# A change to a kernel

A Trainium2 kernel in raw Bass. Each change is traced through the code before it is run; then its result is given, and at the end why.

## The inputs

From the reference program:

~~~python
kernel_name = 'mk_early_fusion_d1_tok_img768_r4_2cabc1'
~~~

The reference program's inputs, by name, type and shape:

~~~text
x: float32 [8, 3, 96, 96]
txt: float32 [8, 512, 192]
L0_tok_W: float32 [192, 768]
L0_tok_b: float32 [192]
L0_attn_Wq: float32 [192, 192]
L0_attn_Wk: float32 [192, 192]
L0_attn_Wv: float32 [192, 192]
L0_attn_Wo: float32 [192, 192]
L0_attn_gammas: float32 [3]
L0_attn_gn_weight: float32 [192]
L0_attn_gn_bias: float32 [192]
L0_ffn_router_w: float32 [16, 192]
L0_ffn_w1: float32 [192, 3072]
L0_ffn_w2: float32 [3072, 192]
~~~

## The kernel

This version passes the check below. Parts that the changes do not touch are left out, as marked.

~~~python
import math
from contextlib import ExitStack
import concourse.bass as bass
from concourse import mybir
F32 = mybir.dt.float32
F32R = mybir.dt.float32r
ALU = mybir.AluOpType
ACT = mybir.ActivationFunctionType
AX = mybir.AxisListType
P = 128
B = 8
D = 192
IMG = 36
TXT = 512
L = IMG + TXT
NT = -(-L // P)
LAST = L - (NT - 1) * P
HALF = L // 2
H = 3
HD = D // H
KT = 6
EPS = 1e-5
NEG = -3.0e38
SUMS = 64
KEY_LAST = SUMS + NT - 1
LX = (NT - 1) * P + KEY_LAST
WIDTH = [LX - I * P for I in range(NT)]
OFF = [sum(WIDTH[:I]) for I in range(NT)]
PW = sum(WIDTH)
E = 16
# ... lines 31 to 42 left out
FROM = [sum(WIDTHS[:t]) for t in range(NTT)]
SEG = 4
U_BANK = 3
# ... lines 46 to 48 left out
def rows(I):
    return P if I < NT - 1 else LAST
def width(t):
    return WIDTHS[t]
def down_banks(t):
# ... lines 54 to 59 stand in the diff
    ctx = ExitStack()
    staging = ExitStack()
# ... lines 62 to 65 left out
    with ctx:
# ... lines 67 to 83 left out
        ident = sb("ident", [P, P])
        ct = sb("ct", [E, TW])
        ps = ctx.enter_context(nc.psum_tensor("ps", [P, 8, 512], F32))
        psf = ps[:, :, :].rearrange("p b n -> p (b n)")
# ... lines 88 to 100 left out
        both = overlay(
            [("decay", [P, H, L], F32), ("xn", [P, NT, 256], F32),
             ("xa_hi", [P, LX], F32R), ("xa_lo", [P, LX], F32R), ("xb", [P, LX], F32R),
             ("q01_hi", [P, L], F32R), ("q01_lo", [P, L], F32R), ("k01_hi", [P, L], F32R), ("k01_lo", [P, L], F32R),
             ("q2", [P, L], F32R), ("k2_hi", [P, L], F32R), ("k2_lo", [P, L], F32R),
             ("sc0", [P, PW], F32), ("sc1", [P, PW], F32), ("pr1", [P, PW], F32)],
# ... lines 107 to 109 left out
        decay, xn, xa_hi, xa_lo, xb, q01_hi, q01_lo, k01_hi, k01_lo, q2, k2_hi, k2_lo, sc0, sc1, pr1 = both[0]
        w2_hi, w2_lo, w2_r, *others = both[1]
        sc = [sc0, sc1]
# ... lines 113 to 115 left out
        pt = sb("pt", [P, 4, 512])
        x2_0 = sb("x2_0", [P, 3, TW], F32R)
        (pr0,), (x2_1,) = overlay([("pr0", [P, PW], F32)], [("x2_1", [P, 3, TW], F32R)])
        pr, x2 = [pr0, pr1], [x2_0, x2_1]
        (ot,), (out_a, out_r) = overlay([("ot", [P, 2, L], F32)], [("out_a", [P, TW], F32), ("out_r", [P, TW], F32)])
# ... lines 121 to 128 left out
        y01_hi, y01_lo, y2 = y[:, 0, :], y[:, 1, :], y[:, 2, :]
        st6, mv, veps = sb("st6", [P, NT, 6]), sb("mv", [P, NT, 2]), sb("veps", [P, NT])
# ... lines 131 to 140 left out
        gst, gmv, gtot = sb("gst", [P, 2, 12]), sb("gmv", [P, 2, 2]), sb("gtot", [P, 2, 2])
# ... lines 142 to 149 left out
        comb_dram = nc.dram_tensor("comb_dram", [E, TOKENS], F32).ap()
        h_dram = nc.dram_tensor("h_dram", [TOKENS, D], F32).ap()
# ... lines 152 to 158 left out
        ln1_var, ln1_rstd, ln1_normed, xn_ready = sem("ln1_var"), sem("ln1_rstd"), sem("ln1_normed"), sem("xn_ready")
        ln2_rstd, ln2_normed = sem("ln2_rstd"), sem("ln2_normed")
        xt_done, xt_ext, xt_hi, xt_lo = sem("xt_done"), sem("xt_ext"), sem("xt_hi"), sem("xt_lo")
        qk_done, qk_hi, qk_lo = sem("qk_done"), sem("qk_hi"), sem("qk_lo")
        v_done, v_copied = sem("v_done"), sem("v_copied")
        s_done, decayed, nm_ready = sem("s_done"), sem("decayed"), sem("nm_ready")
        exp_done, den_ready, probs_ready = sem("exp_done"), sem("den_ready"), sem("probs_ready")
        probs_scaled = sem("probs_scaled")
        pt_done, pt_copied = sem("pt_done"), sem("pt_copied")
        o_done, o_copied = sem("o_done"), sem("o_copied")
        gn_part, gn_sum, gn_var = sem("gn_part"), sem("gn_sum"), sem("gn_var")
# ... lines 170 to 172 left out
        x2t_done, x2_hi, x2_lo = sem("x2t_done"), sem("x2_hi"), sem("x2_lo")
        lg_done, l_sub, l_exp = sem("lg_done"), sem("l_sub"), sem("l_exp")
        comb_ready, ct_done, ct_copied, ct_stored = sem("comb_ready"), sem("ct_done"), sem("ct_copied"), sem("ct_stored")
# ... lines 176 to 183 left out
        h_stored, ld_res = sem("h_stored"), [sem(f"ld_res{i}") for i in range(3)]
        block = ctx.enter_context(nc.Block())
# ... lines 186 to 196 stand in the diff
            return ap[:rows(I), bass.ds(b, 1), I, :].rearrange("p a d -> p (a d)")
        @block.sync
        def _(sp):
            def load_h(b0, b1, s):
                src = txt[b0:b1]
                sp.dma_start(h[IMG:P, b0:b1, 0, :], src[:, 0:P - IMG, :].rearrange("b p d -> p b d")).then_inc(s, 16)
                for I in range(1, NT - 1):
                    lo = I * P - IMG
                    sp.dma_start(h[:, b0:b1, I, :], src[:, lo:lo + P, :].rearrange("b p d -> p b d")).then_inc(s, 16)
                sp.dma_start(h[0:LAST, b0:b1, NT - 1, :], src[:, TXT - LAST:TXT, :].rearrange("b p d -> p b d")).then_inc(s, 16)
# ... lines 207 to 222 left out
            sp.dma_start(decay[:, :, :], shifted[:, :, 0:L]).then_inc(ld_decay, 16)
            def store_ct(t):
                n = width(t)
                sp.wait_ge(ct_copied, t + 1)
                sp.dma_start(comb_dram[:, FROM[t]:FROM[t] + n], ct[:, 0:n]).then_inc(ct_stored, 16)
            def store_h(u):
                sp.wait_ge(wo_added, nth(u, 3, 3))
                dst = h_dram[bass.ds(u * L, L), :]
                src = h[:, bass.ds(u, 1), :, :].rearrange("p a t d -> p (a t) d")
                sp.dma_start(dst[0:(NT - 1) * P, :].rearrange("(t p) d -> p t d", p=P), src[:, 0:NT - 1, :]).then_inc(h_stored, 16)
                sp.dma_start(dst[(NT - 1) * P:L, :], src[0:LAST, NT - 1, :]).then_inc(h_stored, 16)
# ... lines 234 to 239 left out
                sp.dma_start(res[t % 3][:r, :, :], by_segment(h_dram, t)).then_inc(ld_res[t % 3], 16)
            def load_w2(p):
# ... lines 242 to 248 stand in the diff
                        load_res(t)
                sp.wait_ge(w1_split, nth(b, 1, 1))
                if more:
                    sp.dma_start(w1_raw, w1[:, :, bass.ds((b + 1) * W1_SHARE, W1_SHARE)]).then_inc(ld_w1, 16)
                else:
                    load_w2(0)
                    load_w2(1)
                if later:
                    store_h(b - 2)
            iterations(sp, body)
            def gates(t, first, end):
                n = width(t)
                for e in range(first, end):
# ... lines 262 to 266 left out
                    src = comb_dram[e, FROM[t]:FROM[t] + n].partition_broadcast(P)
                    sp.dma_start(gate[e % 4][:, 0:n], src).then_inc(ld_gate[e % 4], 16)
# ... lines 269 to 307 left out
        def _(pool):
# ... lines 309 to 355 left out
            def gn_coefficients(t):
                pool.wait_ge(gn_var, nth(t, 1, 1))
# ... lines 358 to 368 left out
            def split_w2(p):
                part, raw = slice(p * W2_PART, (p + 1) * W2_PART), w2_raw[p % 2]
                pool.wait_ge(ld_w2[p % 2], 16 * (p // 2 + 1))
                if p == 0:
                    pool.wait_ge(exp_done, nth(LB, H, H))
                pool.tensor_copy(w2_hi[:, part, :], raw[:, :, 0:P])
                pool.tensor_copy(w2_r[:, part, :], raw[:, :, P:256])
                pool.drain()
# ... lines 377 to 383 stand in the diff
                if more:
                    rstd_of(b + 1, ln1_var, rstd, mv, veps, nmr, ln1_rstd)
                halve_w1(b)
                if tail:
                    gn_coefficients(b - 1)
                if more:
                    twice(ln1_normed, nth(b, 1, 1), xn, xn_ready)
# ... lines 391 to 403 left out
        def _(sc_eng):
            a = sc_eng
            def copy(dst, src):
                return a.activation(dst, src, ACT.Copy)
# ... lines 408 to 417 left out
            def second_norm(t, segs=range(SEG)):
# ... lines 419 to 421 left out
                for g in segs:
                    last = a.activation(xn2[:r, g, 0:D], res[t % 3][:r, g, :], ACT.Identity, bias=nmrb[:r, g:g + 1],
                                        scale=rstdb[:r, g:g + 1])
                if SEG - 1 in segs:
                    last.then_inc(ln2_normed, 1)
            def norm_apply(b, rs, nmean, rs_ready, dst, normed, tiles=range(NT)):
                a.wait_ge(rs_ready, nth(b, 1, 1))
                for I in tiles:
                    r = rows(I)
                    last = a.activation(dst[:r, I, 0:D], tokens(h, b, I), ACT.Identity, bias=nmean[:r, I:I + 1],
                                        scale=rs[:r, I:I + 1])
                last.then_inc(normed, 1)
            def x_hi(b, c):
                a.wait_ge(xt_ext, nth(b, 2, c + 1))
                copy((xa_hi, xb)[c][:, :], psf[:, 1024 * c:1024 * c + LX]).then_inc(xt_hi, 1)
            def halves(bank):
                return ps[:, bank:bank + 2, 0:HALF]
            def two(ap):
                return ap.rearrange("p (a n) -> p a n", a=2)
            def scale_probs(b):
                a.wait_ge(den_ready, nth(b, 1, 1))
                for I in range(2):
                    t = pr[0][:, OFF[I]:OFF[I] + WIDTH[I]]
# ... lines 445 to 451 stand in the diff
                    copy(two(dst[:, :]), halves(bank)).then_inc(qk_hi, 1)
            def v_copy(b, parts):
                for i, (bank, t0, n) in enumerate(((6, 0, 2), (7, 2, 2), (3, 4, 1))):
                    if i not in parts:
# ... lines 456 to 458 left out
                    src = ps[:r, bank, 0:256 * n].rearrange("p (t d) -> p t d", t=n)
                    copy(v[:r, t0:t0 + n, 0:HD], src[:, :, 0:HD])
                    copy(v[:r, t0:t0 + n, P + HD:3 * P], src[:, :, HD:256]).then_inc(v_copied, 1)
            def exps(b, hh, tiles=range(NT)):
                s = hh % 2
                if hh == 0 and not (isinstance(b, int) and b == 0):
                    a.wait_ge(pt_done, nth(b - 1, 4 * H, 4 * H))
                for I in tiles:
                    if I == 0:
                        a.wait_ge(nm_ready, nth(b, 2 * H, 2 * hh + 1))
                    elif I == 1:
                        a.wait_ge(nm_ready, nth(b, 2 * H, 2 * hh + 2))
                        a.activation(zero_score[s][:, :], nm[s][:, :], ACT.Exp)
                    r = rows(I)
                    cols = slice(OFF[I], OFF[I] + WIDTH[I])
                    last = a.activation(pr[s][:r, cols], sc[s][:r, cols], ACT.Exp, bias=nm[s][:r, I:I + 1],
# ... lines 475 to 492 stand in the diff
                if i == 0 and not (isinstance(b, int) and b == 0):
                    a.wait_ge(y_lo, nth(b - 1, 2, 1))
                tail = 64 * i
                copy(ot[:, i, 0:512], ps[:, main, :])
                copy(ot[:, i, 512:L], ps[:, main + 1, tail:tail + LAST]).then_inc(o_copied, 1)
# ... lines 498 to 503 left out
            def y_whole(t, i):
                y_of(ot[:, i, :], i).then_inc(y_hi, 1)
            def x2_round(t, c, bank=U_BANK):
                n = width(t)
                a.wait_ge(x2t_done, nth(t, 2, c + 1))
                copy(x2[t % 2][:, 2 * c, 0:n], ps[:, bank, 0:n]).then_inc(x2_hi, 1)
            def logits_exp(t):
                r = width(t) // SEG
                a.wait_ge(l_sub, t + 1)
                a.activation(lexp[:r, :, :], lsub[:r, :, :], ACT.Exp).then_inc(l_exp, 1)
            def comb_copy(t, bank=U_BANK):
                n = width(t)
                a.wait_ge(ct_done, t + 1)
# ... lines 517 to 561 stand in the diff
                o_copy(b, 0)
                if more:
                    x_hi(b + 1, 0)
                    x_hi(b + 1, 1)
                exps(b, 2, (1, 2, 3, 4))
# ... lines 567 to 577 left out
            def act_round(j):
# ... lines 579 to 582 left out
                copy(act_hi[j % 3][:, 0:n], act[j % 3][:, 0:n]).then_inc(act_hi_ready, 1)
            def acc_copy(t):
# ... lines 585 to 588 left out
                else:
                    a.wait_ge(y_lo, nth(LB, 2, 2))
# ... lines 591 to 599 stand in the diff
                    y_round(LB, 0)
                    y_whole(LB, 0)
                elif k == 8:
                    y_round(LB, 1)
                    y_whole(LB, 1)
# ... lines 605 to 644 left out
        def _(dve):
# ... lines 646 to 664 left out
            def norm_stats(b, s6, m2, ve, signal):
                norm_parts(b, s6)
                dve.drain()
                norm_join(s6, m2, ve, signal)
# ... lines 669 to 711 left out
            def two(ap):
                return ap.rearrange("p (a n) -> p a n", a=2)
# ... lines 714 to 718 left out
            def x_lo(b, chunks=(0, 1)):
                for c in chunks:
                    dve.wait_ge(xt_hi, nth(b, 2, c + 1))
                    if c == 0:
                        sub(xa_lo[:, :], psf[:, 0:LX], xa_hi[:, :]).then_inc(xt_lo, 1)
# ... lines 724 to 730 stand in the diff
                    dve.wait_ge(qk_hi, nth(b, 4, i + 1))
                    sub(two(dst[p0:P, :]), halves(bank, p0), two(hi[p0:P, :])).then_inc(qk_lo, 1)
            def apply_decay(b, hh):
# ... lines 734 to 750 stand in the diff
                        dve.drain()
                        cols = slice(0, 1) if I == 0 else slice(1, NT)
                        dve.tensor_scalar(nm[s][:, cols], mx[s][:, cols], -1.0, None, ALU.mult).then_inc(nm_ready, 1)
            def normalise(b, hh):
                s = hh % 2
                dve.wait_ge(exp_done, nth(b, H, hh + 1))
                dve.tensor_tensor(den[s][:, :], zero_score[s][:, :], lower_count[:, :], ALU.mult)
                dve.drain()
                dve.tensor_tensor(den[s][:, :], den[s][:, :], row_sum[s][:, :], ALU.add)
                dve.drain()
                last = dve.reciprocal(inv_den[s][:, :], den[s][:, :])
                if hh == 2:
                    last.then_inc(den_ready, 1)
                dve.drain()
                for I in range(2 if hh == 2 else 0, NT):
# ... lines 766 to 776 stand in the diff
                dve.drain()
# ... lines 778 to 784 stand in the diff
                dve.tensor_tensor(gtmp[:, :], gtot[:, :, 0], gtot[:, :, 0], ALU.mult)
                dve.drain()
# ... lines 787 to 794 stand in the diff
                for i in parts:
                    bank, t0, n = banks[i], 2 * i, (2, 2, 1)[i]
                    r = P if n == 2 else LAST
                    dve.wait_ge(wo_done, nth(t, 3, i + 1))
                    dst = h[:r, bass.ds(t, 1), t0:t0 + n, :].rearrange("p a t d -> p (a t) d")
                    src = ps[:r, bank, 0:256 * n].rearrange("p (t d) -> p t d", t=n)[:, :, 0:D]
                    dve.tensor_tensor(dst, src, dst, ALU.add).then_inc(wo_added, 1)
                dve.drain()
# ... lines 803 to 814 left out
            def x2_rest(t, c, bank=U_BANK):
                n, dst = width(t), x2[t % 2]
# ... lines 817 to 823 left out
            def router_shift(t, bank=U_BANK):
                r = width(t) // SEG
                dve.wait_ge(lg_done, t + 1)
                parts = ps[:r, bank, 0:SEG * 2 * E].rearrange("p (g i e) -> p g e i", g=SEG, i=2)
                dve.tensor_reduce(lsum[:r, :, :], parts, AX.X, ALU.add)
                dve.drain()
                dve.tensor_reduce(lmax[:r, :], lsum[:r, :, :], AX.X, ALU.max)
                dve.drain()
                dve.tensor_tensor(lsub[:r, :, :], lsum[:r, :, :], wide(lmax[:r, :], E), ALU.subtract).then_inc(l_sub, 1)
# ... lines 833 to 844 left out
            def router_weights(t):
# ... lines 846 to 849 left out
                dve.drain()
# ... lines 851 to 869 stand in the diff
                    x2_rest(0, 1, 5)
# ... lines 871 to 887 stand in the diff
                    if tail:
                        add_attention(t, (6, 4, 5), (0,))
# ... lines 890 to 897 stand in the diff
            iterations(dve, body)
# ... lines 899 to 914 left out
            def add_out(t):
# ... lines 916 to 920 left out
                dve.tensor_tensor(out_t[:r, :, :], rest[:, :, HD:P], hb[:r, :, P:D], ALU.add)
                dve.tensor_tensor(hb[:r, :, 0:P], main, hb[:r, :, 0:P], ALU.add)
                dve.drain()
                dve.tensor_tensor(hb[:r, :, P:D], rest[:, :, 0:HD], out_t[:r, :, :], ALU.add).then_inc(out_ready, 1)
            def beside_first(k):
# ... lines 926 to 931 stand in the diff
                elif k == 8:
                    y_rest(LB)
                elif k == 10:
                    add_attention(LB, (4, 5, 2))
# ... lines 936 to 980 left out
        def _(pe):
            def mm(dst, w, x, start, stop):
                return pe.matmul(dst, w, x, start=start, stop=stop)
            def series(dst, pairs):
                for i, (w, x) in enumerate(pairs):
                    last = mm(dst, w, x, i == 0, i == len(pairs) - 1)
                return last
# ... lines 988 to 997 left out
            for b in range(B):
                at = (b % 2) * D
# ... lines 1000 to 1005 left out
            def x_transpose(b):
                if isinstance(b, int) and b == 0:
                    pe.wait_ge(first_normed, 2)
                else:
                    pe.wait_ge(xn_ready, nth(b - 1, 1, 1))
                    pe.wait_ge(decayed, nth(b - 1, NT * H, NT * H))
                for c in range(2):
                    for I in range(NT):
# ... lines 1014 to 1045 stand in the diff
                    last = series(ps[:r, bank, at:at + 256],
# ... lines 1047 to 1086 stand in the diff
                ah, al, bh, bl = weights(QK_W + V_W, QK_W + V_W + O_W)
                pe.wait_ge(y_lo, nth(t, 2, 1))
                for I in range(NT):
                    r = rows(I)
                    c = slice(I * P, I * P + r)
                    bank, at = banks[I // 2], (I % 2) * 256
                    passes = ((y01_hi, ah), (y01_hi, al), (y01_lo, ah), (y2, bh), (y2, bl))
                    for i, (y, w) in enumerate(passes):
                        if I == 0 and i == 3:
                            pe.wait_ge(y_lo, nth(t, 2, 2))
# ... lines 1097 to 1133 stand in the diff
                tail = 64 if hh == 2 else 0
                cols = slice(hh * P, (hh + 1) * P)
                pe.wait_ge(pt_copied, nth(b, 4 * H, 4 * hh + 2))
                mm(ps[:, main, :], v[:KEY_LAST, 4, cols], pt[:KEY_LAST, 0, :], first, False)
                mm(ps[:, main + 1, tail:tail + LAST], v[:KEY_LAST, 4, cols], pt[:KEY_LAST, 1, 0:LAST], first, last_head)
                mm(ps[:, main, 0:3 * P], v[:, 2, cols], pt[:, 1, 64:64 + 3 * P], False, False)
                pe.wait_ge(pt_copied, nth(b, 4 * H, 4 * hh + 3))
                mm(ps[:, main, :], v[:, 3, cols], pt[:, 2, :], False, False)
                pe.wait_ge(pt_copied, nth(b, 4 * H, 4 * hh + 4))
                mm(ps[:, main, 0:2 * P], v[:, 1, cols], pt[:, 3, 0:2 * P], False, False)
                last = mm(ps[:, main, 0:P], v[:, 0, cols], pt[:, 3, 2 * P:3 * P], False, last_head)
                if last_head:
                    last.then_inc(o_done, 1)
            def x2_transpose(t, c, bank=U_BANK):
                r = width(t) // SEG
                if c == 0:
                    pe.wait_ge(xn2_ready, t + 1)
                    apart(pe, "pe")
                    if t >= 2:
                        pe.wait_ge(ct_copied, t)
                    elif t == 1:
                        pe.wait_ge(o_copied, nth(LB, 2, 2))
                elif bank == U_BANK:
                    pe.wait_ge(x2_lo, nth(t, 2, 1))
                for g in range(SEG):
                    last = pe.transpose(ps[:, bank, g * r:(g + 1) * r], xn2[:r, g, c * P:(c + 1) * P], ident[:r, :r])
                last.then_inc(x2t_done, 1)
            def logits(t, bank=U_BANK):
# ... lines 1162 to 1167 stand in the diff
                    x = [x2[t % 2][:, i, c] for i in range(3)]
                    near, rest = [rw[:, i, :, :].rearrange("p i e -> p (i e)") for i in range(2)]
                    last = series(ps[:r, bank, 2 * E * g:2 * E * (g + 1)], [(x[0], near), (x[1], near), (x[2], rest)])
                last.then_inc(lg_done, 1)
            def comb_transpose(t, bank=U_BANK):
                r = width(t) // SEG
                pe.wait_ge(comb_ready, t + 1)
# ... lines 1175 to 1216 stand in the diff
            x_transpose(0)
            iterations(pe, body)
            def up(j):
                t, k = divmod(j, NW)
                n = width(t)
                if j == 0:
                    pe.wait_ge(w1_split, B)
                if j in (NW, NW + 1) or 2 <= j < NW:
                    pe.wait_ge(gelu_done, j - 1)
                elif j == NW + 2:
                    pe.wait_ge(wo_added, nth(LB, 3, 3))
                elif j > NW + 2:
                    pe.wait_ge(gelu_done, j - 2)
                if k == 0:
                    pe.wait_ge(x2_lo, nth(t, 2, 2))
# ... lines 1232 to 1236 left out
            def down(j):
# ... lines 1238 to 1242 left out
                if j == 0:
                    pe.wait_ge(o_copied, nth(LB, 2, 1))
                if j == NW:
                    pe.wait_ge(wo_added, nth(LB, 3, 3))
# ... lines 1247 to 1249 left out
                hi, lo = act_hi[j % 3][:, 0:n], act_lo[j % 3][:, 0:n]
# ... lines 1251 to 1254 left out
                mm(ps[:, bank + 1, 0:n], w2_r[:, k, :], lo, False, last_k).then_inc(down_done, 1)
            def out_transpose(t):
# ... lines 1257 to 1259 left out
                for g in range(SEG):
                    pe.transpose(ps[:r, bank, g * P:(g + 1) * P], out_a[:, g * r:(g + 1) * r], ident[:, :])
                    last = pe.transpose(ps[:r, bank + 1, g * P:(g + 1) * P], out_r[:, g * r:(g + 1) * r], ident[:, :])
                last.then_inc(outt_done, 1)
# ... lines 1264 to 1272 stand in the diff
                    gn_sums(LB, 4)
                elif k == 9:
                    pe.wait_ge(o_copied, nth(LB, 2, 2))
                    project(LB, (4, 5, 2))
                elif k == 12:
                    x2_transpose(1, 0)
                    pe.wait_ge(wo_added, nth(LB, 3, 3))
# ... lines 1280 to 1284 left out
            def beside(t, k):
# ... lines 1286 to 1293 left out
                elif k == 9:
# ... lines 1295 to 1302 stand in the diff
                if j < NW - 2:
# ... lines 1304 to 1312 left out
                if j >= NW:
# ... lines 1314 to 1321 stand in the diff
           L0_attn_gn_weight, L0_attn_gn_bias, L0_ffn_router_w, L0_ffn_w1, L0_ffn_w2):
# ... lines 1323 to 1328 left out
    q2, k2 = wq[:, 128:], wk[:, 128:]
# ... lines 1330 to 1352 left out
~~~

## The check

Each version is built for the chip and then run in the instruction-level simulator with its race detector on. The run must end, and the outputs must be finite and agree with the reference within bounds. A version can fail by a data race, a semaphore race, a deadlock, NaN or inf, wrong values, a read of memory that it has not written, or a refusal by the build. The simulator fills memory that was never written with NaN and refuses most reads of bytes that still belong to an earlier tile.

## Change 1, to the kernel above

~~~diff
--- before.py
+++ after.py
@@ -54,6 +54,15 @@
     return 4 if t % 2 else 6
 def up_bank(j):
     return j % 2 if j < NW else j % 3
+SCORE_BANKS = [(4, 6), (0, 7), (4, 2)]
+PT_BANKS = [(0, 1, 3, 0), (0, 1, 3, 0), (2, 3, 2, 3)]
+TILE_ORDER = (0, 1, 4, 2, 3)
+LAST_PT = (4, 5, 4, 5)
+def score_at(hh, I):
+    two_banks, third = SCORE_BANKS[hh]
+    if I in (2, 3):
+        return 512 * third + (I - 2) * (L - 2 * P)
+    return 512 * two_banks + {0: 0, 1: L, 4: L + L - P}[I]
 def nth(b, per, k):
     return b * per + k
 def early_fusion(nc, patches, txt, tok_w, tok_b, gammas, gn_w, gn_b, attn_w, w1, w2, out):
@@ -186,11 +195,12 @@
         def apart(eng, name):
             eng.sem_inc(tick[name], 1)
         def iterations(eng, body):
-            body(0, tail=False, later=False, more=True)
-            body(1, tail=True, later=False, more=True)
-            with eng.Fori(2, B - 1) as b:
-                body(b, tail=True, later=True, more=True)
-            body(B - 1, tail=True, later=True, more=False)
+            body(0, tail=False, later=False, more=True, ahead=True)
+            body(1, tail=True, later=False, more=True, ahead=True)
+            with eng.Fori(2, B - 2) as b:
+                body(b, tail=True, later=True, more=True, ahead=True)
+            body(B - 2, tail=True, later=True, more=True, ahead=False)
+            body(B - 1, tail=True, later=True, more=False, ahead=False)
         LB = B - 1
         STEPS = NTT * NW
         def tokens(ap, b, I):
@@ -242,7 +252,7 @@
                 if p >= 2:
                     sp.wait_ge(w2_split, p - 1)
                 sp.dma_start(w2_raw[p % 2], w2[:, p * W2_PART:(p + 1) * W2_PART, :]).then_inc(ld_w2[p % 2], 16)
-            def body(b, tail, later, more):
+            def body(b, tail, later, more, ahead):
                 if not more:
                     sp.wait_ge(h_stored, 32 * (B - 3))
                     for t in range(3):
@@ -377,7 +387,7 @@
                 pool.tensor_tensor(w2_lo[:, part, :], raw[:, :, 0:P], w2_hi[:, part, :], ALU.subtract)
                 pool.tensor_tensor(w2_r[:, part, HD:P], raw[:, :, P + HD:256], w2_r[:, part, HD:P],
                                    ALU.subtract).then_inc(w2_split, 1)
-            def body(b, tail, later, more):
+            def body(b, tail, later, more, ahead):
                 if not more:
                     second_rstd(0)
                     second_twice(0)
@@ -445,7 +455,7 @@
                     last = a.activation(t, t, ACT.Copy, scale=inv_den[0][:, I:I + 1])
                 last.then_inc(probs_scaled, 1)
             def qk_round(b, tiles):
-                for i, (dst, bank) in enumerate(((q01_hi, 6), (k01_hi, 4), (q2, 0), (k2_hi, 2))):
+                for i, (dst, bank) in enumerate(((q01_hi, 6), (q2, 0), (k01_hi, 4), (k2_hi, 0))):
                     if i not in tiles:
                         continue
                     a.wait_ge(qk_done, nth(b, 4, i + 1))
@@ -475,18 +485,19 @@
                                         accum_out=row_sum[s][:r, I:I + 1])
                     if I == NT - 1:
                         last.then_inc(exp_done, 1)
-            def pt_copy(b, hh, groups=(0, 1, 2, 3)):
+            def pt_copy(b, hh, groups=(0, 1, 2, 3), banks=None):
                 for g in groups:
+                    bank = (banks or PT_BANKS[hh])[g]
                     a.wait_ge(pt_done, nth(b, 4 * H, 4 * hh + g + 1))
                     if g == 0:
-                        last = copy(pt[:KEY_LAST, 0, :], ps[:KEY_LAST, 5, :])
+                        last = copy(pt[:KEY_LAST, 0, :], ps[:KEY_LAST, bank, :])
                     elif g == 1:
-                        copy(pt[:KEY_LAST, 1, 0:LAST], ps[:KEY_LAST, 4, 0:LAST])
-                        last = copy(pt[:, 1, 64:64 + 3 * P], ps[:, 4, P:4 * P])
+                        copy(pt[:KEY_LAST, 1, 0:LAST], ps[:KEY_LAST, bank, 0:LAST])
+                        last = copy(pt[:, 1, 64:64 + 3 * P], ps[:, bank, P:4 * P])
                     elif g == 2:
-                        last = copy(pt[:, 2, :], ps[:, 5 if hh else 0, :])
+                        last = copy(pt[:, 2, :], ps[:, bank, :])
                     else:
-                        last = copy(pt[:, 3, 0:3 * P], ps[:, 4 if hh else 1, 0:3 * P])
+                        last = copy(pt[:, 3, 0:3 * P], ps[:, bank, 0:3 * P])
                     last.then_inc(pt_copied, 1)
             def o_copy(b, i, main=6):
                 a.wait_ge(o_done, nth(b, 2, i + 1))
@@ -517,45 +528,46 @@
                 if t:
                     a.wait_ge(ct_stored, 16 * t)
                 copy(ct[:, 0:n], ps[0:E, bank, 0:n]).then_inc(ct_copied, 1)
-            def body(b, tail, later, more):
+            def body(b, tail, later, more, ahead):
                 t = b - 1
                 qk_round(b, (0,))
                 if tail:
                     scale_probs(t)
-                qk_round(b, (1, 2, 3))
-                if tail:
-                    pt_copy(t, 2)
+                qk_round(b, (1, 2))
+                if tail:
+                    pt_copy(t, 2, (0, 1))
+                qk_round(b, (3,))
+                if tail:
+                    pt_copy(t, 2, (2, 3))
                 if not more:
                     second_norm(0)
                 exps(b, 0)
-                if tail:
-                    o_copy(t, 1)
+                exps(b, 1, (0,))
+                if tail:
+                    o_copy(t, 1, 2)
                 if not more:
                     x2_round(0, 0, 4)
                     x2_round(0, 1, 5)
-                exps(b, 1, (0,))
+                exps(b, 1, (1,))
                 v_copy(b, (0,))
-                exps(b, 1, (1,))
+                exps(b, 1, (2,))
                 v_copy(b, (1,))
-                exps(b, 1, (2,))
+                exps(b, 1, (3, 4))
                 v_copy(b, (2,))
-                exps(b, 1, (3,))
-                pt_copy(b, 0, (0, 1))
-                exps(b, 1, (4,))
-                pt_copy(b, 0, (2, 3))
+                pt_copy(b, 0)
                 if more:
                     norm_apply(b + 1, rstd, nmr, ln1_rstd, xn, ln1_normed)
                 else:
                     logits_exp(0)
                 if tail:
                     y_round(t, 0)
+                    y_whole(t, 0)
                 pt_copy(b, 1, (0, 1))
                 if tail:
-                    y_whole(t, 0)
                     y_round(t, 1)
                 pt_copy(b, 1, (2, 3))
                 if not more:
-                    comb_copy(0, 0)
+                    comb_copy(0, 4)
                 if tail:
                     y_whole(t, 1)
                 exps(b, 2, (0,))
@@ -591,9 +603,9 @@
                 copy(out_a[:, 0:n], ps[:, down_banks(t), 0:n]).then_inc(acc_a_copied, 1)
             def beside_first(k):
                 if k == 0:
-                    pt_copy(LB, 2, (0, 1))
+                    pt_copy(LB, 2, (0, 1), LAST_PT)
                 elif k == 1:
-                    pt_copy(LB, 2, (2, 3))
+                    pt_copy(LB, 2, (2, 3), LAST_PT)
                 elif k == 3:
                     o_copy(LB, 1, 2)
                 elif k == 7:
@@ -724,7 +736,7 @@
                     else:
                         sub(xb[HD:P, :], psf[HD:P, 1024:1024 + LX], xb[HD:P, :]).then_inc(xt_lo, 1)
             def qk_rest(b, tiles):
-                for i, (dst, hi, bank) in enumerate(((q01_lo, q01_hi, 6), (k01_lo, k01_hi, 4), (q2, q2, 0), (k2_lo, k2_hi, 2))):
+                for i, (dst, hi, bank) in enumerate(((q01_lo, q01_hi, 6), (q2, q2, 0), (k01_lo, k01_hi, 4), (k2_lo, k2_hi, 0))):
                     if i not in tiles:
                         continue
                     p0 = HD if dst is q2 else 0
@@ -734,17 +746,12 @@
                 s = hh % 2
                 for I in range(NT):
                     r, n = rows(I), L - P * I
-                    if I <= 2:
-                        dve.wait_ge(s_done, nth(b, 3 * H, 3 * hh + I + 1))
+                    if hh != 1 and I in (0, 2):
+                        dve.wait_ge(s_done, nth(b, 4, hh + 1 + I // 2))
                         apart(dve, "dve")
-                    dst, tab = sc[s][:r, OFF[I]:OFF[I] + n], decay[:r, hh, 0:n]
-                    if I == 0:
-                        dst, tab, src = two(dst), two(tab), ps[:, 0:2, 0:HALF]
-                    elif I == 1:
-                        src = ps[:, 2, 0:n]
-                    else:
-                        src = ps[:r, 3, S_AT[I]:S_AT[I] + n]
-                    dve.tensor_tensor_reduce(out=dst, in0=src, in1=tab, scale=1.0 / 8, scalar=0.0 if I else NEG,
+                    at = score_at(hh, I)
+                    dve.tensor_tensor_reduce(out=sc[s][:r, OFF[I]:OFF[I] + n], in0=psf[:r, at:at + n],
+                                             in1=decay[:r, hh, 0:n], scale=1.0 / 8, scalar=0.0 if I else NEG,
                                              op0=ALU.mult, op1=ALU.max,
                                              accum_out=mx[s][:r, I:I + 1]).then_inc(decayed, 1)
                     if I in (0, NT - 1):
@@ -766,11 +773,12 @@
                     t = pr[s][:rows(I), OFF[I]:OFF[I] + WIDTH[I]]
                     last = dve.tensor_scalar(t, t, inv_den[s][:rows(I), I:I + 1], None, ALU.mult)
                 last.then_inc(probs_ready, 1)
+            def gn_stats(t, i):
+                dve.wait_ge(o_copied, nth(t, 2, i + 1))
+                for j in range(2):
+                    dve.bn_stats(gst[:, i, 6 * j:6 * j + 6], ot[:, i, j * HALF:(j + 1) * HALF])
             def gn_partial(t):
-                for i in range(2):
-                    dve.wait_ge(o_copied, nth(t, 2, i + 1))
-                    for j in range(2):
-                        dve.bn_stats(gst[:, i, 6 * j:6 * j + 6], ot[:, i, j * HALF:(j + 1) * HALF])
+                gn_stats(t, 1)
                 dve.drain()
                 for i in range(2):
                     dve.bn_aggr(gmv[:, i, :], gst[:, i, :])
@@ -778,7 +786,7 @@
                 dve.tensor_tensor(gtmp[:, :], gmv[:, :, 0], gmv[:, :, 0], ALU.mult)
                 dve.drain()
                 dve.tensor_tensor(gmv[:, :, 1], gmv[:, :, 1], gtmp[:, :], ALU.add).then_inc(gn_part, 1)
-            def gn_variance(t, bank=2):
+            def gn_variance(t, bank=7):
                 dve.wait_ge(gn_sum, nth(t, 1, 1))
                 dve.tensor_copy(gtot[:, :, :], ps[:, bank, GN_AT:GN_AT + 4].rearrange("p (i k) -> p i k", i=2))
                 dve.drain()
@@ -787,8 +795,9 @@
                 dve.tensor_tensor(gvar[:, :], gtot[:, :, 1], gtmp[:, :], ALU.subtract)
                 dve.drain()
                 dve.tensor_scalar(gvar[:, :], gvar[:, :], 0.0, EPS, ALU.max, ALU.add).then_inc(gn_var, 1)
-            def y_rest(t):
-                for i, (p0, lo, hi) in enumerate(((0, y01_lo, y01_hi), (HD, y2, y2))):
+            def y_rest(t, parts=(0, 1)):
+                for i in parts:
+                    p0, lo, hi = ((0, y01_lo, y01_hi), (HD, y2, y2))[i]
                     dve.wait_ge(y_hi, nth(t, 2, i + 1))
                     sub(lo[p0:P, :], ot[p0:P, i, :], hi[p0:P, :]).then_inc(y_lo, 1)
             def add_attention(t, banks, parts=(0, 1, 2)):
@@ -851,19 +860,22 @@
                 dve.tensor_tensor(chosen[:r, :, :], left[:r, :, :], lexp[:r, :, :], ALU.mult)
                 dve.drain()
                 dve.tensor_tensor(comb[:r, :, :], chosen[:r, :, :], wide(tinv[:r, :], E), ALU.mult).then_inc(comb_ready, 1)
-            def body(b, tail, later, more):
+            def body(b, tail, later, more, ahead):
                 t = b - 1
                 if isinstance(b, int) and b == 0:
                     dve.wait_ge(ld_h, 16 * NT)
-                qk_rest(b, (0, 1, 2, 3))
+                qk_rest(b, (0, 1, 2))
+                if tail:
+                    gn_stats(t, 0)
+                else:
+                    norm_stats(b + 1, st6, mv, veps, ln1_var)
                 if not more:
                     second_norm(0)
+                qk_rest(b, (3,))
                 if isinstance(b, int) and b == 0:
                     dve.wait_ge(ld_decay, 16)
                     dve.wait_ge(consts, 3)
                 apply_decay(b, 0)
-                if more:
-                    norm_stats(b + 1, st6, mv, veps, ln1_var)
                 apply_decay(b, 1)
                 if not more:
                     x2_rest(0, 0, 4)
@@ -871,17 +883,22 @@
                 normalise(b, 0)
                 if tail:
                     gn_partial(t)
-                normalise(b, 1)
-                if tail:
                     gn_variance(t)
                 if not more:
-                    router_shift(0, 2)
+                    router_shift(0, 7)
+                normalise(b, 1)
+                if not more:
                     router_top(0)
                     router_left(0)
                     router_weights(0)
                 apply_decay(b, 2)
                 if tail:
-                    y_rest(t)
+                    y_rest(t, (0,))
+                if ahead:
+                    dve.wait_ge(ln1_rstd, nth(b, 1, 2))
+                    norm_stats(b + 2, st6, mv, veps, ln1_var)
+                if tail:
+                    y_rest(t, (1,))
                 if more:
                     x_ext(b + 1)
                     x_lo(b + 1, (0,))
@@ -890,8 +907,8 @@
                     x_lo(b + 1, (1,))
                     if tail:
                         add_attention(t, (6, 4, 5), (1, 2))
-                if not more:
-                    add_attention(t, (4, 3, 5))
+                else:
+                    add_attention(t, (5, 2, 3))
                 normalise(b, 2)
             x_ext(0)
             x_lo(0)
@@ -926,6 +943,7 @@
                 if k == 1:
                     second_norm(1)
                 elif k == 3:
+                    gn_stats(LB, 0)
                     gn_partial(LB)
                 elif k == 5:
                     gn_variance(LB, 4)
@@ -1014,32 +1032,34 @@
                         bank, at = (2 * c, I * P) if I < NT - 1 else (2 * c + 1, 0)
                         last = pe.transpose(ps[:, bank, at:at + P], xn[:, I, c * P:(c + 1) * P], ident[:, :])
                     last.then_inc(xt_done, 1)
-            def qk(b, tail, later):
-                for tile, bank in ((0, 6), (1, 4), (2, 0), (3, 2)):
-                    if tile == 0 and tail:
+            def qk(b, tail, later, tiles):
+                for i in tiles:
+                    tile, bank = ((0, 6), (2, 0), (1, 4), (3, 0))[i]
+                    if i == 0 and tail:
                         pe.wait_ge(o_copied, nth(b - 1, 2, 1))
                         if later:
                             pe.wait_ge(wo_added, nth(b - 2, 3, 1))
-                    if tile == 1 and later:
+                    if i == 2 and later:
                         pe.wait_ge(wo_added, nth(b - 2, 3, 3))
+                    if i == 3:
+                        pe.wait_ge(qk_lo, nth(b, 4, 2))
                     ah, al, bh, bl = weights(tile * P, (tile + 1) * P)
                     passes = ((ah, xa_hi, xt_hi, 1), (al, xa_hi, None, 0), (ah, xa_lo, xt_lo, 1), (bh, xb, xt_lo, 2), (bl, xb, None, 0))
-                    for i, (w, x, written, k) in enumerate(passes):
-                        if tile == 0 and written:
+                    for p, (w, x, written, k) in enumerate(passes):
+                        if i == 0 and written:
                             pe.wait_ge(written, nth(b, 2, k))
                         for n in range(2):
-                            last = mm(ps[:, bank + n, 0:HALF], w, x[:, n * HALF:(n + 1) * HALF], i == 0, i == len(passes) - 1)
+                            last = mm(ps[:, bank + n, 0:HALF], w, x[:, n * HALF:(n + 1) * HALF], p == 0, p == len(passes) - 1)
                     last.then_inc(qk_done, 1)
             def values(b, tail):
                 ah, al, bh, bl = weights(QK_W, QK_W + V_W)
                 for I in range(NT):
                     if I == 0:
-                        if tail:
-                            pe.wait_ge(o_copied, nth(b - 1, 2, 2))
-                        else:
-                            pe.wait_ge(qk_lo, nth(b, 4, 2))
-                    if I == NT - 1:
+                        pe.wait_ge(decayed, nth(b, NT * H, NT))
+                    if I == 2:
                         pe.wait_ge(decayed, nth(b, NT * H, 2 * NT))
+                    if I == NT - 1 and tail:
+                        pe.wait_ge(o_copied, nth(b - 1, 2, 2))
                     r = P if I < NT - 1 else KEY_LAST
                     c = slice(I * P, I * P + r)
                     bank, at = (6 + I // 2, (I % 2) * 256) if I < NT - 1 else (3, 0)
@@ -1047,40 +1067,34 @@
                                   [(xa_hi[:, c], ah), (xa_hi[:, c], al), (xa_lo[:, c], ah), (xb[:, c], bh), (xb[:, c], bl)])
                     if I in (1, 3, 4):
                         last.then_inc(v_done, 1)
-            def scores(b, hh, tail, more):
-                if hh < 2:
-                    g = slice(HD * hh, HD * hh + HD)
-                    pairs = ((q01_hi, k01_hi), (q01_hi, k01_lo), (q01_lo, k01_hi))
-                else:
-                    g = slice(0, P)
-                    pairs = ((q2, k2_hi), (q2, k2_lo))
-                for I in range(NT):
-                    if hh == 0 and I < 2:
-                        pe.wait_ge(qk_lo, nth(b, 4, 3 + I))
-                    elif hh and I in (0, 1, 2):
-                        k = (hh - 1) * NT + (1, 2, NT)[I]
-                        pe.wait_ge(decayed, nth(b, NT * H, k))
-                        if hh == 2 and I == 1 and tail:
-                            pe.wait_ge(gn_var, nth(b - 1, 1, 1))
-                        if hh == 2 and I == 1 and not more:
-                            pe.wait_ge(l_sub, 1)
-                        if hh == 2 and I == 2:
-                            pe.wait_ge(v_copied, nth(b, 3, 3))
-                    r, n = rows(I), L - P * I
-                    q = slice(I * P, I * P + r)
-                    if I == 0:
-                        parts = [(ps[:, 0, 0:HALF], 0, HALF), (ps[:, 1, 0:HALF], HALF, L)]
-                    elif I == 1:
-                        parts = [(ps[:, 2, 0:n], P, L)]
-                    else:
-                        parts = [(ps[:r, 3, S_AT[I]:S_AT[I] + n], I * P, L)]
-                    for dst, m0, m1 in parts:
-                        last = series(dst, [(a_[g, q], b_[g, m0:m1]) for a_, b_ in pairs])
-                    if I in (0, 1, 4):
+            def score_parts(hh, I):
+                at = score_at(hh, I)
+                cuts = (0, 512, L) if I == 0 else (I * P, L)
+                return [(psf[:rows(I), at + m0 - I * P:at + m1 - I * P], m0, m1) for m0, m1 in zip(cuts, cuts[1:])]
+            def scores_pair(b):
+                pe.wait_ge(qk_lo, nth(b, 4, 4))
+                passes = ((q01_hi, k01_hi), (q01_hi, k01_lo), (q01_lo, k01_hi))
+                for I in TILE_ORDER:
+                    q = slice(I * P, I * P + rows(I))
+                    for both in zip(score_parts(0, I), score_parts(1, I)):
+                        for i, (a_, b_) in enumerate(passes):
+                            for hh, (dst, m0, m1) in enumerate(both):
+                                g = slice(HD * hh, HD * hh + HD)
+                                last = mm(dst, a_[g, q], b_[g, m0:m1], i == 0, i == len(passes) - 1)
+                    if I in (4, 3):
                         last.then_inc(s_done, 1)
-            def gn_sums(t, bank=2):
-                if bank == 2:
-                    pe.wait_ge(decayed, nth(t + 1, NT * H, NT + 2))
+            def scores_third(b, more):
+                if not more:
+                    pe.wait_ge(x2_lo, nth(0, 2, 2))
+                for I in TILE_ORDER:
+                    q = slice(I * P, I * P + rows(I))
+                    for dst, m0, m1 in score_parts(2, I):
+                        last = series(dst, [(q2[:, q], k[:, m0:m1]) for k in (k2_hi, k2_lo)])
+                    if I in (4, 3):
+                        last.then_inc(s_done, 1)
+            def gn_sums(t, bank=7):
+                if bank == 7:
+                    pe.wait_ge(v_copied, nth(t + 1, 3, 2))
                 pe.wait_ge(gn_part, nth(t, 1, 1))
                 mm(ps[:, bank, GN_AT:GN_AT + 4], head_mean[:, :], gmv[:, :, :].rearrange("p i k -> p (i k)"), True, True).then_inc(gn_sum, 1)
             def project(t, banks):
@@ -1097,37 +1111,30 @@
                         last = mm(ps[:r, bank, at:at + D], y[:, c], w, i == 0, i == len(passes) - 1)
                     if I in (1, 3, 4):
                         last.then_inc(wo_done, 1)
-            def probs_transpose(b, hh, groups=(0, 1, 2, 3)):
+            def probs_transpose(b, hh, groups=(0, 1, 2, 3), banks=None):
                 s = hh % 2
-                def tile(dst, I, J):
-                    n = P if J < NT - 1 else KEY_LAST
-                    at = OFF[I] + (J - I) * P
-                    return pe.transpose(dst, pr[s][:, at:at + n], ident[:, :])
+                def tile(bank, at, I, J):
+                    n, src = (P if J < NT - 1 else KEY_LAST), OFF[I] + (J - I) * P
+                    return pe.transpose(ps[:n, bank, at:at + P], pr[s][:, src:src + n], ident[:, :])
                 for g in groups:
+                    bank = (banks or PT_BANKS[hh])[g]
                     if g == 0:
                         pe.wait_ge(probs_ready, nth(b, H, hh + 1))
                         if hh == 2:
                             pe.wait_ge(probs_scaled, nth(b, 1, 1))
                         for I in range(NT - 1):
-                            last = tile(ps[:KEY_LAST, 5, I * P:(I + 1) * P], I, NT - 1)
+                            last = tile(bank, I * P, I, NT - 1)
                     elif g == 1:
-                        tile(ps[:KEY_LAST, 4, 0:P], NT - 1, NT - 1)
+                        tile(bank, 0, NT - 1, NT - 1)
                         for I in range(3):
-                            last = tile(ps[:, 4, (I + 1) * P:(I + 2) * P], I, 2)
+                            last = tile(bank, (I + 1) * P, I, 2)
                     elif g == 2:
-                        if hh:
-                            pe.wait_ge(pt_copied, nth(b, 4 * H, 4 * hh + 1))
-                        else:
-                            pe.wait_ge(decayed, nth(b, NT * H, NT + 1))
                         for I in range(4):
-                            last = tile(ps[:, 5 if hh else 0, I * P:(I + 1) * P], I, 3)
+                            last = tile(bank, I * P, I, 3)
                     else:
-                        if hh:
-                            pe.wait_ge(pt_copied, nth(b, 4 * H, 4 * hh + 2))
-                        bank = 4 if hh else 1
                         for I in range(2):
-                            tile(ps[:, bank, I * P:(I + 1) * P], I, 1)
-                        last = tile(ps[:, bank, 2 * P:3 * P], 0, 0)
+                            tile(bank, I * P, I, 1)
+                        last = tile(bank, 2 * P, 0, 0)
                     last.then_inc(pt_done, 1)
             def attend(b, hh, main=6):
                 first, last_head = hh != 1, hh != 0
@@ -1162,6 +1169,7 @@
                 r = width(t) // SEG
                 pe.wait_ge(x2_lo, nth(t, 2, 2))
                 if t == 0:
+                    pe.wait_ge(v_copied, nth(LB, 3, 2))
                     pe.wait_ge(rw_ready, 1)
                 for g in range(SEG):
                     c = slice(g * r, (g + 1) * r)
@@ -1175,42 +1183,48 @@
                 for g in range(SEG):
                     last = pe.transpose(ps[0:E, bank, g * r:(g + 1) * r], comb[:r, g, :], ident[:r, :r])
                 last.then_inc(ct_done, 1)
-            def body(b, tail, later, more):
+            def body(b, tail, later, more, ahead):
                 t = b - 1
-                qk(b, tail, later)
-                if tail:
-                    pe.wait_ge(qk_lo, nth(b, 4, 2))
+                qk(b, tail, later, (0, 1, 2))
+                if tail:
                     probs_transpose(t, 2, (0, 1))
-                scores(b, 0, tail, more)
-                if tail:
+                qk(b, tail, later, (3,))
+                if tail:
+                    pe.wait_ge(pt_copied, nth(t, 4 * H, 2 * 4 + 2))
                     probs_transpose(t, 2, (2, 3))
-                    pe.wait_ge(qk_lo, nth(b, 4, 1))
-                    attend(t, 2)
-                scores(b, 1, tail, more)
+                scores_pair(b)
+                if tail:
+                    attend(t, 2, 2)
                 if not more:
+                    pe.wait_ge(decayed, nth(b, NT * H, NT))
                     x2_transpose(0, 0, 4)
                     x2_transpose(0, 1, 5)
                 values(b, tail)
+                scores_third(b, more)
+                probs_transpose(b, 0, (0, 1))
+                pe.wait_ge(v_copied, nth(b, 3, 3))
+                probs_transpose(b, 0, (2,))
+                pe.wait_ge(pt_copied, nth(b, 4 * H, 1))
+                probs_transpose(b, 0, (3,))
                 if not more:
-                    pe.wait_ge(decayed, nth(b, NT * H, NT + 2))
-                    logits(0, 2)
-                probs_transpose(b, 0)
+                    logits(0, 7)
                 if tail:
                     gn_sums(t)
-                pe.wait_ge(v_copied, nth(b, 3, 3))
+                if tail:
+                    pe.wait_ge(gn_var, nth(t, 1, 1))
+                if not more:
+                    pe.wait_ge(l_sub, 1)
                 attend(b, 0)
                 pe.wait_ge(pt_copied, nth(b, 4 * H, 4))
-                probs_transpose(b, 1, (0, 1))
-                scores(b, 2, tail, more)
-                probs_transpose(b, 1, (2, 3))
+                probs_transpose(b, 1, (0, 1, 2))
+                pe.wait_ge(pt_copied, nth(b, 4 * H, 4 + 1))
+                probs_transpose(b, 1, (3,))
                 if not more:
                     pe.wait_ge(decayed, nth(b, NT * H, 2 * NT + 1))
-                    comb_transpose(0, 0)
+                    comb_transpose(0, 4)
                 attend(b, 1)
                 if more:
                     x_transpose(b + 1)
-                else:
-                    pe.wait_ge(decayed, nth(b, NT * H, NT * H))
                 if tail and more:
                     pe.wait_ge(o_copied, nth(b, 2, 1))
                     project(t, (6, 4, 5))
@@ -1264,9 +1278,11 @@
             def beside_first(k):
                 if k == 0:
                     pe.wait_ge(wo_added, nth(LB - 1, 3, 3))
-                    probs_transpose(LB, 2, (0, 1))
+                    pe.wait_ge(ct_copied, 1)
+                    probs_transpose(LB, 2, (0, 1), LAST_PT)
                 elif k == 1:
-                    probs_transpose(LB, 2, (2, 3))
+                    pe.wait_ge(pt_copied, nth(LB, 4 * H, 2 * 4 + 2))
+                    probs_transpose(LB, 2, (2, 3), LAST_PT)
                 elif k == 2:
                     attend(LB, 2, 2)
                 elif k == 4:
@@ -1295,8 +1311,7 @@
                     logits(t + 1)
                 elif k == 14:
                     comb_transpose(t + 1)
-            project(LB - 1, (4, 3, 5))
-            pe.wait_ge(ct_copied, 1)
+            project(LB - 1, (5, 2, 3))
             up(0)
             up(1)
             for j in range(STEPS):
@@ -1314,8 +1329,7 @@
                     beside(*divmod(j, NW))
             out_transpose(NTT - 1)
 DVE_TILES = 2
-GN_AT = L - P
-S_AT = {2: 0, 3: L - 2 * P, 4: (L - 2 * P) + (L - 3 * P)}
+GN_AT = 256
 def _stack(np, wt):
     return np.ascontiguousarray(np.stack([wt[0:128], np.concatenate([wt[128:192], wt[128:192]])], axis=1))
 def kernel(x, txt, L0_tok_W, L0_tok_b, L0_attn_Wq, L0_attn_Wk, L0_attn_Wv, L0_attn_Wo, L0_attn_gammas,
~~~

### Trace

1. The diff, hunk by hunk.
   - Helpers: `SCORE_BANKS`, `PT_BANKS`, `TILE_ORDER`, `LAST_PT` and `score_at`.
   - `iterations`: a flag `ahead`, with B-2 peeled off the loop.
   - SP and Pool: only the `body` signature changes.
   - ACT: qk order is q01, q2, k01, k2 in banks 6, 0, 4, 0. `pt_copy` takes its banks from the table. `body` is reordered, and `o_copy(t, 1, 2)` reads banks 2 and 3.
   - DVE: the same qk order, decay with 4 `s_done` per b, `gn_stats` split off, variance from bank 7, `y_rest` in parts, and `norm_stats(b + 2)`.
   - PE: `qk` takes tiles, `values` has new waits, `scores_pair` and `scores_third` replace `scores`, `probs_transpose` takes banks, and `attend(t, 2, 2)` moves. The projection of LB - 1 uses (5, 2, 3).
   - `GN_AT` becomes 256.

2. Score placement. L = 548, LAST = 36. Head 0: tile 0 is at 2048..2595 (bank 4 and 36 columns of bank 5), tile 1 at 2596..3015, tile 4 at 3016..3051, all below 3072. Tiles 2 and 3 take columns 0..291 and 292..455 of bank 6. The cuts (0, 512, 548) keep each matmul in one bank. Head 1 takes 0, 1, 7 and head 2 takes 4, 5, 2. The interleaved row groups 0-63 and 64-127 write different banks, so the row-tile rule of the Trainium skill's PSUM page is kept. Groups in one bank close one after another, so a start flag harms no open sum.

3. `s_done`. PE adds one after tile 4 and one after tile 3, in both score functions: 4 per b. DVE waits for 4b+1, 4b+2 for head 0 and 4b+3, 4b+4 for head 2. Head 1 is covered by 4b+2. The counts agree.

4. `qk` at a middle trip, b = 3. i=0 writes banks 6 and 7 after `o_copied` 5 and `wo_added` 4. i=1 writes 0 and 1, after i=0 waited for both `xt_lo` values, so the x reads are finished. i=2 writes 4 and 5 after `wo_added` 6. i=3 reuses banks 0 and 1: `pe.wait_ge(qk_lo, nth(b, 4, 2))` waits for the q2 residue, which itself followed the ACT copy. Closed.

5. Head 2 transposes of t = 2. Groups 0, 1 write banks 2, 3, free since `xt_lo`. Then `pe.wait_ge(pt_copied, nth(t, 4 * H, 2 * 4 + 2))` is 24+10 = 34, so groups 2, 3 may rewrite banks 2, 3. ACT will read those with `pt_copy(t, 2, (2, 3))`, raising `pt_copied` to 35 and 36. Could this deadlock? ACT copies groups 0, 1 before `qk_round(b, (3,))`, so 34 is reached. No cycle.

6. Next on PE: `scores_pair(b)`, then `attend(t, 2, 2)`. `attend` opens with `pe.wait_ge(pt_copied, nth(b, 4 * H, 4 * hh + 2))`, again 34, which already holds. Then come `mm(ps[:, main, :], ...)` into bank 2 and two matmuls into banks 3 and 2. The waits for 35 and 36 come only after these. Are the ACT reads of groups 2 (bank 2) and 3 (bank 3) ordered before these writes by something else?

7. The only other wait between is in `scores_pair`: `pe.wait_ge(qk_lo, nth(b, 4, 4))`. DVE raises it in `qk_rest(b, (3,))` after `qk_hi` 4b+4. ACT raises that in `qk_round(b, (3,))`, which comes before `pt_copy(t, 2, (2, 3))` in its body. The chain therefore ends before the two reads. `gn_stats(t, 0)` waits on `o_copied` 2t+1, older still. No wait on `exp_done`, `nm_ready` or `decayed` stands on PE there. Nothing orders ACT's `copy(pt[:, 2, :], ps[:, bank, :])` from bank 2, or the group 3 copy from bank 3, with the first three matmuls of `attend`. The pair is open on every trip with `tail`, first at b = 1, t = 0, where the wait value is 10. The score matmuls probably give the copies time, but that is timing and no order.

8. The same question in the tail. `beside_first` uses `LAST_PT` = (4, 5, 4, 5) with `attend(LB, 2, 2)`, so the transposes and the output lie in different banks. Heads 0 and 1 use (0, 1, 3, 0) against banks 6 and 7. The overlap belongs to the body only. Before the change the body's head 2 went through 5 and 4 with output in 6, disjoint as well.

9. `values`. Bank 6 waits for `decayed` 15b+5, bank 7 for 15b+10, and bank 3 for `o_copied` 2b. At b = 0 bank 3 was released by `xt_lo`. `scores_third` needs 4, 5 (head 0 decayed) and 2 (`o_copied`): closed; on the last trip `x2_lo` covers 4 and 5.

10. Head 0 transposes write banks 0, 1 after `decayed` 15b+10, bank 3 after `v_copied` 3b+3, and bank 0 again after `pt_copied` 12b+1. Head 1 waits for 12b+4, then 12b+5 for bank 0. `gn_sums` in bank 7 waits for `v_copied` 3(t+1)+2, and `attend(b, 0)` into 6 and 7 waits for `gn_var`. All are ordered.

11. The removed `decayed` wait before `project(LB - 1, (5, 2, 3))`: `project` waits for `y_lo`, raised by `y_rest(t, (0,))`, which DVE runs after `apply_decay(b, 2)`. DVE's reads of banks 5 and 2 therefore precede it. `comb_transpose(0, 4)` waits for 2·5+1, the sole head 2 tile that touches bank 4. Closed.

12. `norm_stats(b + 2)` waits for `ln1_rstd` b+2, the value `norm_apply(b + 1)` uses, so `mv` and `veps` are free. `ahead` runs for b = 0..5 and reaches 7, and b = 0 supplies image 1 through the `else`. Counts close with no deadlock.

13. Weighing. The one fault found is the unordered pair of step 7: PE writes banks 2 and 3 while ACT's reads of those banks have no wait behind them. It exists on any schedule from b = 1. Values would probably survive, so the race detector is expected to report first, as a PSUM access race.

Verdict before the run: it fails with a data race (chance of passing: 8 in 100).

### Result

The version failed with a data race.

~~~text
PsumBankConflict: PSUM bank conflict (core 0): PE WRITE(ps) and the earlier Activation READ(ps) both use PSUM bank 2, partitions 0-31, and nothing orders them: the earlier instruction is Activation instruction #67 and engine PE is only synchronized with Activation instructions through #66.
Prior Instruction I-907 : ACT Activation wait:S[pt_done]>=11 out=[dt.float32@pt_set+1024:[[2048, 128], [1, 512]]] in=[dt.float32@ps_set+1024:[[4096, 128], [1, 512]], 0, 1, 0] func=ActivationFunctionType.Copy  update:S[pt_copied]++1
Current Instruction I-5535 :  PE Matmult wait:S[pt_copied]>=10 out=[dt.float32@ps_set+1024:[[4096, 128], [1, 512]]] in=[dt.float32@pt_set:[[2048, 68], [1, 512]], dt.float32@v_set+1792:[[1920, 68], [1, 128]]] start_tensor_calc=True stop_tensor_calc=False tile_size=(128, 128) tile_position=(0, 0) 
~~~

## Trying a fix

Steps 6 and 7 of the trace found this. Activation instruction #67, the bank 2 copy waiting for `pt_done` 11, is group 2 at t = 0. The PE matmul waits only for `pt_copied` 10 and knows Activation through #66. `attend(t, 2, 2)` therefore needs 12 first, after both copies.

~~~diff
--- before.py
+++ after.py
@@ -1195,4 +1195,5 @@
                 scores_pair(b)
                 if tail:
+                    pe.wait_ge(pt_copied, nth(t, 4 * H, 4 * H))
                     attend(t, 2, 2)
                 if not more:
~~~

The wait for 12t + 12 puts the reads of banks 2 and 3 before all output matmuls of head 2. ACT needs only `pt_done` 12t + 11 and 12t + 12, which PE raises before `scores_pair(b)`, so no cycle arises, and later increments need later transposes. The tail uses disjoint banks and needs nothing. The remaining risk is a second bank or buffer conflict hidden behind this one; the printed waits for the other reused banks appear closed. Chance of passing: 85 in 100.

The patched version passed the check.

The run confirms that a wait for 12t + 12 before `attend(t, 2, 2)` removes the reported conflict without a deadlock, and that the check finds no other fault; the patched version was not run on a chip. The patch cures the fault. It gives up the overlap of the first matmul, which needs only 12t + 11, with the group 3 copy. The printed lines show no other place to mend.

## Why change 1 failed

The deciding rule is in the Trainium skill's PSUM page: two engines that touch one bank and quadrant need a semaphore between them. In its body the old kernel staged head 2 in banks 5 and 4 and wrote its output to 6 and 7, so `attend` could open on the first two groups alone. An overlap on the chip would raise `PSUM_COLLISION` and could give wrong reads, and a matmul that wrote first would overwrite transposes not yet copied. No run on a chip shows whether the matmuls of `scores_pair` always give the copies enough time.

The trace in hindsight. Steps 6 and 7 decided it and hold, and the pair reported is the one that step 7 expects first, at b = 1 and t = 0. The message confirms the bank 2 half. The bank 3 pair, group 3's read against the second matmul, follows from the code but is not named; the wait for 12 covers it too. The pass of the patched version supports the closures in steps 9 to 12. Step 12 rests partly on left-out lines around `norm_stats` and `rstd_of`.

To carry over. When a change moves a matmul output or a staging tile to another PSUM bank, compare the waits before the first write with the last access to that bank, read or write, by another engine. A wait that sufficed for separate banks may count only the first half of the copies.
